# A change to a kernel

A Trainium2 kernel in raw Bass. Each change is traced through the code before it is run; then its result is given, and at the end why.

## The inputs

The reference program's inputs, by name, type and shape:

~~~text
L0_attn_x: float32 [2, 1024, 512]
L0_attn_Wq: float32 [512, 512]
L0_attn_bq: float32 [512]
L0_attn_Wk: float32 [512, 512]
L0_attn_bk: float32 [512]
L0_attn_Wv: float32 [512, 512]
L0_attn_bv: float32 [512]
L0_attn_Wo: float32 [512, 512]
L0_attn_bo: float32 [512]
L0_ffn_gate_w: float32 [1792, 512]
L0_ffn_gate_su: float32 [1792, 4]
L0_ffn_gate_sv: float32 [4, 512]
L0_ffn_up_w: float32 [1792, 512]
L0_ffn_up_su: float32 [1792, 4]
L0_ffn_up_sv: float32 [4, 512]
L0_ffn_down_w: float32 [512, 1792]
L0_ffn_down_su: float32 [512, 4]
L0_ffn_down_sv: float32 [4, 1792]
L1_attn_in_proj_w: float32 [10304, 512]
L1_attn_conv_weight: float32 [6144, 4]
L1_attn_conv_bias: float32 [6144]
L1_attn_dt_bias: float32 [64]
L1_attn_A_log: float32 [64]
L1_attn_D: float32 [64]
L1_attn_norm_weight: float32 [4096]
L1_attn_out_proj_w: float32 [512, 4096]
L1_ffn_w_gate_up: float32 [2752, 512]
L1_ffn_w_down: float32 [512, 1376]
~~~

## The kernel

This version passes the check below. Parts that the changes do not touch are left out, as marked.

~~~python
from contextlib import ExitStack
import concourse.bass as bass
from concourse import mybir
ALU = mybir.AluOpType
ACT = mybir.ActivationFunctionType
AX = mybir.AxisListType
F32 = mybir.dt.float32
F32R = mybir.dt.float32r
BF16 = mybir.dt.bfloat16
B, L, D = 2, 1024, 512
P = 128
TT = L // P
KT = D // P
HALF = 512
EPS = 1e-5
NEG = -1e30
AH, HD = 32, 16
QUAD = 4
NQ = AH // QUAD
VW = HD + 1
ROWS = 3 * HD
NF0 = 1792 // P
NF1 = (1376 + P - 1) // P
RANK = 4
STACK_AT = (0, 32, 64)
STACK = STACK_AT[-1] + RANK
MH, MP, MN, MG, MK = 64, 64, 128, 8, 4
HPG = MH // MG
GI = HPG * MP
XT = GI // P
CT = XT + 2
UNITS = 2 * MG
CPH = HALF // P
PROJ_AT = [(0, 1), (2,), (3, 4), (5,)]
SPLIT_AT = {1: (0, 1), 2: (2,), 3: (3, 4), 4: (5,)}
# ... lines 36 to 41 stand in the diff
def build(nc, x, w_attn, qk_bias, bv, bo, w_ffn0, lr0, lr0_const, w_ffn1,
          w_mamba, w_dt, conv_par, dt_bias, a_log, d_skip, out):
    ctx = ExitStack()
    with ctx:
        def sb(name, shape, dt=F32, stack=ctx):
            return stack.enter_context(nc.sbuf_tensor(name, shape, dt))
        def sem(name):
            return ctx.enter_context(nc.semaphore(name))
        banks = ctx.enter_context(nc.psum_tensor("banks", [P, 8, HALF], F32))
        bank = [banks[:, i, :] for i in range(8)]
        X = sb("X", [P, TT, D])
        Y = sb("Y", [P, TT, D])
        xhi = sb("xhi", [P, KT, L], F32R)
        xlo = sb("xlo", [P, KT, L], F32R)
# ... lines 56 to 58 left out
        after = sb("after", [P, P])
        after_r = sb("after_r", [P, P], F32R)
        quarter = sb("quarter", [P, P])
        half_neg = sb("half_neg", [P, TT])
        stats = sb("stats", [P, 2, TT, 6])
        mv = sb("mv", [P, 2, TT, 2])
        var_eps = sb("var_eps", [P, 2, TT])
        neg_mean = sb("neg_mean", [P, 2, TT])
        rstd = sb("rstd", [P, 2, TT])
        shift = sb("shift", [P, 2, TT])
        with ExitStack() as s:
            sb("under_xn", [P, XN_AT], stack=s)
            xn = sb("xn", [P, 2, D], stack=s)
        with ExitStack() as s:
            sb("under_x_next", [P, TT * AH * VW], stack=s)
            x_next = sb("x_next", [P, TT, D], stack=s)
        with ExitStack() as s:
            V = sb("V", [P, TT, AH, VW], stack=s)
            with ExitStack() as s2:
                stack_q = [sb("stack_q0", [P, QUAD, L], F32R, stack=s2)]
                stack_k = [sb("stack_k0", [P, QUAD, L], F32R, stack=s2)]
                part_hi = [sb("part_hi", [P, 2, L], F32R, stack=s2)[:]]
                part_lo = [sb("part_lo", [P, 2, L], F32R, stack=s2)[:]]
                wqk_raw = sb("wqk_raw", [P, 2, D], stack=s2)
                wqk_hi = sb("wqk_hi", [P, 2, D], F32R, stack=s2)
                wqk_lo = sb("wqk_lo", [P, 2, D], F32R, stack=s2)
                qk_b = sb("qk_b", [P, 2, 2], stack=s2)
                probs = [sb(f"probs{i}", [P, QUAD, HALF], stack=s2) for i in range(2)]
# ... lines 87 to 91 left out
                ot = sb("ot", [P, HALF], stack=s2)
                mask_qk = sb("mask_qk", [P, HALF], stack=s2)
# ... lines 94 to 97 left out
                with ExitStack() as s3:
                    wv_raw = sb("wv_raw", [P, KT, D], stack=s3)
                    wv_hi = sb("wv_hi", [P, KT, D], F32R, stack=s3)
                    wv_lo = sb("wv_lo", [P, KT, D], F32R, stack=s3)
                    bv_sb = sb("bv_sb", [P, D], stack=s3)
                with ExitStack() as s3:
                    stack_q.append(sb("stack_q1", [P, QUAD, L], F32R, stack=s3))
                    stack_k.append(sb("stack_k1", [P, QUAD, L], F32R, stack=s3))
        with ExitStack() as s:
            sb("under_values", [P, TT, AH, VW], stack=s)
            wo_raw = sb("wo_raw", [P, KT, D], stack=s)
            wo_hi = sb("wo_hi", [P, KT, D], F32R, stack=s)
            wo_lo = sb("wo_lo", [P, KT, D], F32R, stack=s)
# ... lines 111 to 127 stand in the diff
            wdt_lo = sb("wdt_lo", [P, KT, MH], F32R, stack=s)
            dtb = sb("dtb", [P, MH], stack=s)
            alog = sb("alog", [P, MH], stack=s)
            neg_a = sb("neg_a", [P, MH], stack=s)
            dsk = sb("dsk", [P, MH], stack=s)
        with ExitStack() as s:
            EC, WE, ED, DTH, AHI, ALO = range(6)
            tab = sb("tab", [P, 6, TT, MH], stack=s)
            d_half = sb("d_half", [P, MH], stack=s)
            with ExitStack() as s2:
                cpar = sb("cpar", [P, CT * (MK + 1) + XT], stack=s2)
                m_raw = sb("m_raw", [P, 2, D], stack=s2)
                wx_hi = sb("wx_hi", [P, CT, D], F32R, stack=s2)
                wx_lo = sb("wx_lo", [P, CT, D], F32R, stack=s2)
                wg_hi = sb("wg_hi", [P, KT, D], F32R, stack=s2)
                wg_lo = sb("wg_lo", [P, KT, D], F32R, stack=s2)
                wy_hi = sb("wy_hi", [P, XT, D], F32R, stack=s2)
                wy_lo = sb("wy_lo", [P, XT, D], F32R, stack=s2)
                gt = sb("gt", [P, 6, TT, HPG], stack=s2)
                gd = sb("gd", [P, 2, HPG], stack=s2)
                xbc = [sb(f"xbc{i}", [P, CT, HALF], stack=s2) for i in range(2)]
                carry = sb("carry", [P, CT, MK - 1], stack=s2)
                conv = [sb(f"conv{i}", [P, HALF], stack=s2) for i in range(2)]
                with ExitStack() as s3:
                    dt_turned = sb("dt_turned", [MH, L], stack=s3)
                    dt_in = sb("dt_in", [P, TT, MH], stack=s3)
                    dt_abs = sb("dt_abs", [P, TT, MH], stack=s3)
                    dt_sp = sb("dt_sp", [P, TT, MH], stack=s3)
                    a_all = sb("a_all", [P, TT, MH], stack=s3)
                    a_r = sb("a_r", [P, TT, MH], F32R, stack=s3)
# ... lines 158 to 171 left out
                yt_hi = sb("yt_hi", [P, XT, P], F32R, stack=s2)
                yt_lo = sb("yt_lo", [P, XT, P], F32R, stack=s2)
# ... lines 174 to 176 left out
        x_in = [sem("x_in0"), sem("x_in1")]
# ... lines 178 to 188 left out
        stacked = [[[sem(f"stacked{buf}_{par}_{h}") for h in range(QUAD)] for par in range(2)] for buf in range(2)]
# ... lines 190 to 196 left out
        F = [{n: sem(f"{n}_{i}") for n in (
            "raw_in0", "raw_in1", "lr_const", "lr_zero", "lr_ready", "lr_done", "weff", "w_ready", "g_done", "u_done", "sg_done",
# ... lines 199 to 206 left out
        proj_done, gate_done = sem("proj_done"), sem("gate_done")
# ... lines 208 to 224 left out
        def held(eng, semaphore, value):
            eng.wait_ge(semaphore, value)
            eng.sem_inc(held_waits, 1)
        def leave(eng, b, phase):
            eng.drain().then_inc(phase_end, 1)
        def enter(eng, b, phase):
            held(eng, phase_end, START + b * (5 * PHASES) + 5 * phase)
        STEPS = [(s, (j,)) for s in range(2) for j in range(CPH * (s + 1))]
        PIECES = [(h, i, s, min((i + 1) * P - s * HALF, HALF), s == i // CPH)
                  for h in range(QUAD) for i in range(TT) for s in range(i // CPH + 1)]
        NS, NP = len(STEPS), len(PIECES)
        def blocks(n):
            s, keys = STEPS[n]
            at, out = 0, []
            for j in keys:
                lo = max(j * P - s * HALF, 0)
                out.append((j, lo, at, HALF - lo))
                at += HALF - lo
# ... lines 243 to 247 left out
        def attention_order():
            pieces = [(t, n) for t in range(NQ) for n in range(NP)]
            def some(count):
                for _ in range(count):
# ... lines 252 to 326 left out
                bank_of[use[:3]], before[use[:3]] = k, last.get(k)
                last[k] = release(use)
                if not main:
                    first_scores = dict(last)
            return bank_of, before, first_scores
        RING_BANK, BEFORE, FIRST_SCORES = ring_banks()
        FREE_COUNTS = {"part_lo_ready": (part_lo_ready, 16), "mt_ready": (mt_ready, NQ), "ring_free": (ring_free, FREE)}
        def g_place(n, t, s):
            if t < 2:
                return s * 2 + t
# ... lines 337 to 344 stand in the diff
            return m_raw if e_in_row == 3 and h == 0 else xn
        def m_uses(last):
            uses = []
            for c in range(TT):
                s = c // CPH
                if not (last and s == 1):
                    uses += [("proj", s * CT + ft) for ft in PROJ_AT[c % CPH]]
                uses.append(("gate", c))
            return uses
        @block.sync
        def _(sp):
# ... lines 356 to 360 left out
            with sp.Fori(0, B) as b:
                enter(sp, b, ATT)
                def load_qk(f):
                    if f > 0:
                        held(sp, wqk_ready, b * 8 + 2 * f)
                    if f > 1:
                        held(sp, part_lo_ready, b * 16 + 4 * (f - 1))
# ... lines 368 to 370 left out
                def stack(t):
                    f, par = t // 2, t % 2
                    held(sp, part_hi_ready, b * 16 + 4 * f + 4)
                    held(sp, part_lo_ready, b * 16 + 4 * f + 4)
                    if t >= 4:
                        held(sp, pv_done, b * (NQ * NS) + (t - 3) * NS)
# ... lines 377 to 384 left out
                def put_maxima(t):
                    held(sp, mt_ready, b * NQ + t + 1)
# ... lines 387 to 403 left out
                held(sp, v_used, b + 1)
# ... lines 405 to 408 left out
                for t in range(1, NQ):
# ... lines 410 to 412 left out
                    if t + 3 == NQ - 1:
                        for par in range(2):
                            for h in range(QUAD):
                                held(sp, stacked[1][par][h], (b + 1) * (2 * STACKED))
                        for h in range(2):
                            sp.dma_start(X[:, h * CPH:(h + 1) * CPH, :], x_half(b, h)).then_inc(x_kept[h], 16)
                held(sp, pv_done, b * (NQ * NS) + (NQ - 2) * NS)
                sp.dma_start(wo_raw[:], w_attn[3 * KT:4 * KT].rearrange("n p c -> p n c")).then_inc(wo_in, 16)
                sp.dma_start(bo_sb[:], bo).then_inc(wo_in, 16)
                leave(sp, b, ATT)
# ... lines 423 to 444 stand in the diff
                    if n % 2:
                        load(n // 2, 0)
                held(sp, F[0]["lr_zero"], b + 1)
                for at in STACK_AT:
                    sp.dma_start(lrc_raw[at:at + RANK, :], lr0_const).then_inc(F[0]["lr_const"], 16)
                ffn_loads(0, w_ffn0, NF0, True)
                enter(sp, b, FFN0)
                for dst, src in ((wdt_raw[:], w_dt), (dtb[:], dt_bias), (alog[:], a_log), (dsk[:], d_skip)):
                    sp.dma_start(dst, src).then_inc(dt_w_in, 16)
                sp.dma_start(cpar[:], conv_par[0]).then_inc(cpar_in, 16)
                def m_load(g, at, use, first=False):
                    if not first:
                        held(sp, m_split, b * (MG * W_PER_G) + use - 1)
# ... lines 458 to 460 left out
                leave(sp, b, FFN0)
                enter(sp, b, STEPS_DT)
                for n in range(2, CT):
                    m_load(0, n, n)
                leave(sp, b, STEPS_DT)
                def m_group(g, last):
                    for n in range(CT, W_PER_G):
                        m_load(g, n, g * W_PER_G + n)
                    if not last:
                        for n in range(CT - 1):
                            m_load(g + 1, n, g * W_PER_G + (W_PER_G + n))
                        held(sp, conv_ready, b * PROJ_PER_B + g * (2 * CT) + 2 * CT)
                        held(sp, m_split, b * (MG * W_PER_G) + g * W_PER_G + W_PER_G)
                        sp.dma_start(cpar[:], conv_par[g + 1]).then_inc(cpar_in, 16)
                        m_load(g + 1, CT - 1, g * W_PER_G + (W_PER_G + CT - 1))
# ... lines 476 to 483 stand in the diff
                sp.wait_ge(out_done[h], START + B * 16)
        @block.tensor
        def _(pe):
            pe.wait_ge(consts_ready, 1)
            def three(dst, a_hi, a_lo, w_hi, w_lo, kt, first, last):
                pe.matmul(dst, a_hi(kt), w_hi(kt), start=first, stop=False)
                pe.matmul(dst, a_lo(kt), w_hi(kt), start=False, stop=False)
                return pe.matmul(dst, a_hi(kt), w_lo(kt), start=False, stop=last)
            def tokens(dst, i, w_hi, w_lo, cols=None):
# ... lines 493 to 497 left out
            def features(dst, w_hi, w_lo, s):
                tok = slice(s * HALF, (s + 1) * HALF)
# ... lines 500 to 515 left out
            def factor(b, n, p, par, m, first=False):
                f = F[0]
# ... lines 518 to 522 left out
                    pe.wait_ge(f["weff"], (b * n + t) * 3 + m - 1)
                if m < 2:
                    for k in range(KT):
                        r = pe.matmul(dst[:, k * P:(k + 1) * P],
                                      f_lrc[:, m * D + k * P:m * D + (k + 1) * P],
                                      f_lr[par][:, m * P:(m + 1) * P], start=True, stop=True,
                                      skip_group_check=True)
                else:
                    r = pe.matmul(dst[:], f_lr[par][:, 2 * P:3 * P], f_lrc[:, 2 * D:3 * D],
                                  start=True, stop=True)
# ... lines 533 to 541 stand in the diff
                        pe.wait_ge(f["hf_done"], b * n * 2 + (g_place(n, t - 1, s) + 1))
# ... lines 543 to 553 stand in the diff
                    for i in (i, i + 1):
                        place = t * TT + i if middle else dn_place(n, t, i)
                        if middle or place >= 2:
                            pe.wait_ge(f["dn_used"], b * n * TT + (place - 1))
                        tok = slice(i * P, (i + 1) * P)
                        three(bank[6 + i % 2][:], lambda k: h_hi[par][:, tok], lambda k: h_lo[par][:, tok],
                              lambda k: f_hi[par][:, 2, :], lambda k: f_lo[par][:, 2, :], 0, True, True
                              ).then_inc(f["dn_done"], 1)
                def step(p, par, middle=True):
                    t = p * 2 + par
                    for q in range(4):
                        if lowrank and q < 3:
                            factor(b, n, p + 1, par, q)
                        (gate if q % 2 == 0 else up)(t + 1, 1 - par, q // 2, middle)
                        down(t, par, 2 * q, middle)
# ... lines 569 to 638 left out
            with pe.Fori(0, B) as b:
                normed(b * 4, 1)
                enter(pe, b, ATT)
# ... lines 642 to 646 left out
                for what, *arg in ORDER:
                    use = (what, *arg[:2])
                    if what == "proj":
                        f, use_f, part = arg
                        which, tok = use_f // 2, slice(use_f % 2 * HALF, (use_f % 2 + 1) * HALF)
# ... lines 652 to 667 left out
                    elif what == "piece":
                        t, n = arg
                        h, i, s, cols, _ = PIECES[n]
# ... lines 671 to 674 left out
                        pe.matmul(bank[RING_BANK[use]][:, 0:cols], stack_q[buf][base:base + ROWS, h, i * P:(i + 1) * P],
                                  stack_k[buf][base:base + ROWS, h, s * HALF:s * HALF + cols],
# ... lines 677 to 683 left out
                    elif what == "score":
# ... lines 685 to 696 left out
                        for j, lo, at, w in blocks(n):
                            r = pe.matmul(bank[h][:, at:at + w],
                                          stack_k[buf][base:base + ROWS + 2, h, j * P:(j + 1) * P],
                                          stack_q[buf][base:base + ROWS + 2, h, s * HALF + lo:(s + 1) * HALF],
# ... lines 701 to 703 left out
                    elif what == "values":
# ... lines 705 to 709 left out
                        for p in range(2):
                            if keys[-1] * P >= s * HALF:
# ... lines 712 to 714 left out
                        for j, lo, at, w in blocks(n):
                            for h in range(QUAD):
                                r = pe.matmul(bank[6][32 * h:32 * h + VW, lo:HALF], V[:, j, QUAD * t + h, :],
# ... lines 718 to 728 left out
                leave(pe, b, ATT)
                enter(pe, b, PROJ)
# ... lines 731 to 748 left out
                leave(pe, b, PROJ)
                pe.wait_ge(F[0]["weff"], b * NF0 * 3 + 6)
# ... lines 751 to 753 left out
                leave(pe, b, FFN0)
                enter(pe, b, STEPS_DT)
                def steps_in(s):
                    tok = slice(s * HALF, (s + 1) * HALF)
                    for kt in range(KT):
                        r = three(bank[6 + s][0:MH, :], lambda k: wdt_hi[:, k, :], lambda k: wdt_lo[:, k, :],
                                  lambda k: xhi[:, k, tok], lambda k: xlo[:, k, tok], kt, kt == 0, kt == KT - 1)
                    r.then_inc(dt_turned_mm, 1)
                def steps_turn(s):
                    held(pe, dt_turned_ready, b * 2 + s + 1)
                    for i in half(s):
                        pe.transpose(bank[3][:, i * MH:(i + 1) * MH], dt_turned[:, i * P:(i + 1) * P],
                                     ident[0:MH, 0:MH]).then_inc(dt_mm, 1)
# ... lines 767 to 771 left out
                def project(g, s, ft):
                    pe.wait_ge(m_split, b * (MG * W_PER_G) + g * W_PER_G + (ft + 1))
                    features(bank[ft % 2][:], wx_hi[:, ft, :], wx_lo[:, ft, :], s).then_inc(proj_done, 1)
                def bank_read(g, at, uses):
                    if at < 2:
                        pe.wait_ge(conv_ready, b * PROJ_PER_B + CT + g * (2 * CT))
# ... lines 778 to 780 left out
                    if kind == "proj":
                        pe.wait_ge(conv_ready, b * PROJ_PER_B + CT + g * (2 * CT) + (n + 1))
# ... lines 783 to 794 left out
                def turn_out(it, k):
# ... lines 796 to 799 left out
                    if k == XT - 1:
                        r.then_inc(yt_done, 1)
                def turn_x(it, c, k):
# ... lines 803 to 806 left out
                    if k == XT - 1:
# ... lines 808 to 830 left out
                def m_group(g, first, last):
# ... lines 832 to 834 left out
                    for c in range(TT):
# ... lines 836 to 838 left out
                        if c % CPH == 0:
                            pe.wait_ge(xbc_ready, b * PROJ_PER_B + g * (2 * CT) + (s * CT + CT))
                        if c % CPH == 0 or first and c == 1:
                            pe.wait_ge(yt_ready, START + (it if start else it - 1))
                            for k in range(XT):
# ... lines 844 to 848 left out
                        pe.transpose(bank[3][:, 0:P], xbc[s][:, XT, ck], ident[:])
                        pe.matmul(bank[3][:, P:2 * P], xbc[s][:, XT, ck], xbc[s][:, XT + 1, ck],
                                  start=True, stop=True, skip_group_check=True).then_inc(bc_done, 1)
                        turning = {} if start else {8 + k: lambda k=k: turn_out(it - 1, k) for k in range(XT)}
                        while uses[at][0] == "proj":
# ... lines 854 to 858 left out
                            tok = slice(half_ * HALF, (half_ + 1) * HALF)
                            wide(bank[at % 2][:], lambda k: wx_hi[:, ft, k * P:(k + 1) * P],
                                 lambda k: wx_lo[:, ft, k * P:(k + 1) * P],
                                 lambda k: xhi[:, k, tok], lambda k: xlo[:, k, tok], {"done": proj_done, **turning})
# ... lines 863 to 866 left out
                        if c:
                            pe.wait_ge(state_ready, sm + c)
                            pe.matmul(bank[6][:], xbc[s][:, XT + 1, ck], state[:], start=True, stop=True
                                      ).then_inc(inter_done, 1)
                        def out_ahead():
# ... lines 872 to 875 left out
                            project_out(it - 1, {2 + 2 * k: lambda k=k: turn_x(it + 1, c + 1, k) for k in range(XT)}
# ... lines 877 to 899 left out
                for ft in range(CT):
                    if ft == 1:
                        steps_turn(0)
                    if ft >= 2:
                        pe.wait_ge(conv_ready, b * PROJ_PER_B + ft - 1)
# ... lines 905 to 911 left out
                    if ft == 4:
                        decay_sums()
                        leave(pe, b, STEPS_DT)
                pe.wait_ge(dt_exp, b * 3 + 3)
                enter(pe, b, MAMBA)
# ... lines 917 to 923 left out
                for k in range(XT):
# ... lines 925 to 928 left out
                leave(pe, b, MAMBA)
                enter(pe, b, FFN1)
                ffn(b, 1, NF1, False)
                leave(pe, b, FFN1)
        @block.scalar
        def _(act):
# ... lines 935 to 943 left out
            def normed_x(e, e_in_row, tiles):
                src = x_next if e_in_row == 0 else X
                last = tiles[0]
                for i in (*tiles, None):
                    if i is not None:
                        dst = xn_of(e_in_row, i // CPH)
                        if i % CPH == 0:
                            act.wait_ge(rstd_ready[PRE], e * 2 + i // CPH + 1)
                        if i >= 2:
                            act.wait_ge(xt_done, e * TT + i - 1)
                        act.activation(dst[:, i % 2, :], src[:, i, :], ACT.Identity, scale=rstd[:, PRE, i:i + 1],
                                       bias=shift[:, PRE, i:i + 1]).then_inc(xn_ready, 1)
                    if i != tiles[0]:
                        act.wait_ge(xt_done, e * TT + last + 1)
                        act.copy(xhi[:, :, last * P:(last + 1) * P], turned(bank[4 + last % 2])).then_inc(xt_hi, 1)
# ... lines 959 to 964 stand in the diff
                    act.activation(sg[:, s, :], bank[2 * s], ACT.Silu).then_inc(f["sg_done"], 1)
                def hidden_hi(t, par, s, middle=False):
                    place = t * 2 + s if middle else g_place(n, t, s)
                    act.wait_ge(f["hf_done"], b * n * 2 + (place + 1))
                    if middle or t > 1:
                        act.wait_ge(f["dn_done"], b * n * TT + (t - 2) * TT + (s + 1) * CPH)
                    act.copy(h_hi[par][:, s * HALF:(s + 1) * HALF], hf[:, s, :]).then_inc(f["hi_done"], 1)
                e, e_in_row = (b * 4 + 1, 1) if i == 0 else (b * 4 + 3, 3)
                normed_y(e - 1, half(1))
# ... lines 974 to 1011 left out
            with act.Fori(0, B) as b:
                enter(act, b, ATT)
                for what, *arg in ORDER:
                    if what == "proj_hi":
# ... lines 1016 to 1027 left out
                        act.activation(part_hi[f][:, which, s * HALF:(s + 1) * HALF], bank[RING_BANK["proj", f, use]],
                                       ACT.Identity, bias=qk_b[:, f % 2, which:which + 1]).then_inc(part_hi_ready, 1)
                    elif what == "score" and arg[2] % 2:
                        t, n, p = arg[0], arg[1], arg[2] // 2
                        w = sum(width for _, _, _, width in blocks(n))
# ... lines 1033 to 1042 left out
                leave(act, b, ATT)
                enter(act, b, PROJ)
# ... lines 1045 to 1047 left out
                leave(act, b, PROJ)
# ... lines 1049 to 1051 left out
                leave(act, b, FFN0)
                normed_x(b * 4 + 2, 2, half(0))
                enter(act, b, STEPS_DT)
                def split_hi(dst, n, g):
                    act.wait_ge(m_raw_in[n % 2], (b * (MG * W_PER_G // 2) + g * (W_PER_G // 2) + n // 2) * 16 + 16)
                    raw = m_raw[:, n % 2, :]
                    if n >= CT + KT:
                        col = CT * (MK + 1) + (n - CT - KT)
                        act.activation(raw, raw, ACT.Copy, scale=cpar[:, col:col + 1])
                        act.drain()
                    act.copy(dst, raw).then_inc(m_hi, 1)
                def before_conv(src, pi, n, s, first=False):
                    ft, par = n % CT, n % 2
                    act.wait_ge(proj_done, pi + 1)
                    if not first:
                        act.wait_ge(xbc_ready, pi - 1)
                    if not s:
                        act.copy(carry[:, ft, :], src[:, HALF - MK + 1:HALF])
                    o = ft * (MK + 1)
                    act.activation(conv[par][:], src, ACT.Identity, scale=cpar[:, o + MK - 1:o + MK],
                                   bias=cpar[:, o + MK:o + MK + 1]).then_inc(pre_ready, 1)
# ... lines 1073 to 1084 left out
                def m_group(g, first, last):
                    uses = m_uses(last)
                    at = 0
                    p0 = b * PROJ_PER_B + g * (2 * CT) + CT
                    def more_splits(c):
# ... lines 1090 to 1092 left out
                        if c == 1:
                            for k in range(2, XT):
                                split_hi(wy_hi[:, k, :], CT + KT + k, g)
                    for c in range(TT):
# ... lines 1097 to 1107 left out
                        while uses[at][0] == "proj":
                            n = uses[at][1]
                            if n == CT:
                                held(act, cpar_in, (b * MG + g + 2) * 16)
# ... lines 1112 to 1146 left out
                        if not last:
# ... lines 1148 to 1150 left out
                            for ft in SPLIT_AT.get(c, ()):
                                act.wait_ge(proj_done, b * PROJ_PER_B + g * (2 * CT) + (CT + ft + 1))
                                split_hi(wx_hi[:, ft, :], ft, g + 1)
                def first_conv(n):
                    before_conv(bank[n % 2], b * PROJ_PER_B + n, n, 0, n < 2)
                def first_tanh(n):
                    conv_tanh(b * PROJ_PER_B + n, n, 0)
                act.wait_ge(dt_w_in, (b + 1) * 64)
                act.activation(neg_a[:], alog[:], ACT.Exp)
                held(act, cpar_in, (b * MG + 1) * 16)
# ... lines 1161 to 1187 left out
                leave(act, b, STEPS_DT)
# ... lines 1189 to 1193 left out
                enter(act, b, MAMBA)
# ... lines 1195 to 1201 left out
                leave(act, b, MAMBA)
                enter(act, b, FFN1)
                ffn(b, 1, NF1)
                leave(act, b, FFN1)
# ... lines 1206 to 1212 left out
        def _(dve):
# ... lines 1214 to 1232 left out
                    dve.wait_ge(x_added, START + (e * TT + i + 1))
                    stats_of(PRE, X, i)
                moments(PRE, h)
            def norm_lo(e, tiles):
                for i in tiles:
                    dve.wait_ge(xt_hi, e * TT + i + 1)
                    dve.tensor_tensor(xlo[:, :, i * P:(i + 1) * P], bank[4 + i % 2].rearrange("p (k t) -> p k t", t=P),
                                      xhi[:, :, i * P:(i + 1) * P].bitcast(F32), ALU.subtract).then_inc(xt_free, 1)
            def add_y(e, tiles):
                for i in tiles:
# ... lines 1243 to 1255 stand in the diff
                    dve.wait_ge(f["sg_done"], it + 1)
                    dve.wait_ge(f["u_done"], it + 1)
                    dve.tensor_tensor(hf[:, s, :], sg[:, s, :], bank[2 * s + 1], ALU.mult).then_inc(f["hf_done"], 1)
                def hidden_lo(t, par, s, middle=False):
                    it = b * n * 2 + (t * 2 + s if middle else g_place(n, t, s))
                    dve.wait_ge(f["hi_done"], it + 1)
                    cols = slice(s * HALF, (s + 1) * HALF)
                    dve.tensor_tensor(h_lo[par][:, cols], hf[:, s, :], h_hi[par][:, cols].bitcast(F32),
                                      ALU.subtract).then_inc(f["h_ready"], 1)
                def gather(t, i, middle=False):
                    for i in (i, i + 1):
                        dve.wait_ge(f["dn_done"], b * n * TT + (t * TT + i if middle else dn_place(n, t, i)) + 1)
                        if not middle and t == 0:
# ... lines 1269 to 1272 left out
                def step(p, par, middle=True):
                    t = p * 2 + par
                    for q in range(4):
                        if lowrank and q < 3:
                            scale(b, n, p + 1, par, q)
                        if q % 2:
                            hidden(t + 1, 1 - par, q // 2, middle)
                        gather(t, 2 * q, middle)
                        if q % 2:
                            hidden_lo(t + 1, 1 - par, q // 2, middle)
# ... lines 1283 to 1361 left out
            with dve.Fori(0, B) as b:
                enter(dve, b, ATT)
                dve.memset(bank[6], 0.0).then_inc(o_zero, 1)
                dve.memset(V[:, :, :, HD:VW], 1.0)
                held(dve, mask_built, b + 1)
                for what, *arg in ORDER:
                    if what == "proj_lo":
                        f, use = arg
                        which, cols = use // 2, slice(use % 2 * HALF, (use % 2 + 1) * HALF)
# ... lines 1371 to 1385 left out
                    elif what == "piece":
# ... lines 1387 to 1390 left out
                        if diag:
                            held(dve, ring_done, done)
                            dve.tensor_tensor_reduce(out=src, in0=src, in1=mask_qk[:, HALF - cols:HALF], scale=1.0,
# ... lines 1394 to 1430 left out
                leave(dve, b, ATT)
                enter(dve, b, PROJ)
# ... lines 1433 to 1452 left out
                leave(dve, b, PROJ)
                norm_lo(b * 4 + 1, half(0))
                ffn(b, 0, NF0, True)
                leave(dve, b, FFN0)
                norm_lo(b * 4 + 2, half(0))
                moments_y(1)
                enter(dve, b, STEPS_DT)
                def by_token(par_tile):
                    return par_tile[:].unsqueeze(1).broadcast_to([P, TT, MH])
                dve.wait_ge(dt_w_in, (b + 1) * 64)
                dve.tensor_scalar(d_half[:], dsk[:], 0.5, None, ALU.mult)
                def convolve(src, pi, n, s):
                    ft, par = n % CT, n % 2
                    dve.wait_ge(pre_ready, pi + 1)
                    for k in range(MK - 1):
                        lag, o = MK - 1 - k, ft * (MK + 1) + k
                        if s:
                            head = conv[par][:, 0:lag]
                            dve.scalar_tensor_tensor(out=head, in0=carry[:, ft, k:MK - 1], scalar=cpar[:, o:o + 1],
                                                     in1=head, op0=ALU.mult, op1=ALU.add)
                        rest = conv[par][:, lag:HALF]
                        r = dve.scalar_tensor_tensor(out=rest, in0=src[:, 0:HALF - lag], scalar=cpar[:, o:o + 1],
                                                     in1=rest, op0=ALU.mult, op1=ALU.add)
                        if k < MK - 2:
# ... lines 1477 to 1508 left out
                def m_group(g, first, last):
                    uses = m_uses(last)
                    at = 0
                    p0 = b * PROJ_PER_B + g * (2 * CT) + CT
# ... lines 1513 to 1574 left out
                def steps_copy(s):
                    dve.wait_ge(dt_turned_mm, b * 2 + s + 1)
                    dve.tensor_copy(dt_turned[:, s * HALF:(s + 1) * HALF], bank[6 + s][0:MH, :]
                                    ).then_inc(dt_turned_ready, 1)
                def first_conv(n):
                    convolve(bank[n % 2], b * PROJ_PER_B + n, n, 0)
                def first_silu(n):
                    twice_silu(b * PROJ_PER_B + n, n, 0)
# ... lines 1583 to 1591 left out
                dve.tensor_tensor(dt_in[:], bank[3].rearrange("p (c h) -> p c h", h=MH), by_token(dtb), ALU.add
# ... lines 1593 to 1615 left out
                leave(dve, b, STEPS_DT)
# ... lines 1617 to 1621 left out
                enter(dve, b, MAMBA)
                held(dve, m_zero, b + 1)
# ... lines 1624 to 1631 left out
                leave(dve, b, MAMBA)
                moments_y(1, (TT - 1,))
                enter(dve, b, FFN1)
                ffn(b, 1, NF1, False)
                leave(dve, b, FFN1)
# ... lines 1637 to 1640 left out
        def _(pool):
# ... lines 1642 to 1658 left out
            def split(hi, lo, raw):
                pool.tensor_scalar(hi, raw, 1.0, 1.0, ALU.mult, ALU.mult)
                pool.drain()
                return pool.tensor_tensor(lo, raw, hi.bitcast(F32), ALU.subtract)
# ... lines 1663 to 1673 left out
            def factor_tile(b, n, p, par):
                f = F[0]
                held(pool, f[f"raw_in{par}"], (b * ((n + 1 - par) // 2) + p) * 64 + 64)
# ... lines 1677 to 1682 left out
            def first_factors(b, n):
                f = F[0]
                for raw in (lrc_raw, *lr_raw):
                    pool.memset(raw[:], 0.0)
                pool.drain().then_inc(f["lr_zero"], 1)
                held(pool, f["lr_const"], b * 48 + 48)
                pool.tensor_scalar(f_lrc[:], lrc_raw[:], 1.0, 1.0, ALU.mult, ALU.mult)
                pool.drain()
                low = slice(STACK_AT[2], STACK_AT[2] + RANK)
                pool.tensor_tensor(f_lrc[low, :], lrc_raw[low, :], f_lrc[low, :].bitcast(F32), ALU.subtract)
                pool.drain()
                for par in range(2):
# ... lines 1695 to 1700 stand in the diff
                        held(pool, f["weff"], t * 3 + (m + 1))
                    elif m == 0:
                        held(pool, f[f"raw_in{par}"], (b * ((n + 1 - par) // 2) + p) * 16 + 16)
                    split(f_hi[par][:, m, :], f_lo[par][:, m, :], f_raw[par][:, m, :]).then_inc(f["w_ready"], 1)
                def split_tile(p, par, read=None):
                    t = p * 2 + par
                    for m in range(3):
                        if m == 0:
                            held(pool, f["u_done"], b * n * 2 + (t * 2 - 2 if read is None else read))
                        if m == 2:
# ... lines 1711 to 1727 stand in the diff
                if lowrank:
                    factor_tile(b, n, 1, 1)
                for par in range(2):
                    split_tile(1, par, g_place(n, par, 1) + 1)
                    if lowrank:
                        factor_tile(b, n, 2, par)
                with pool.Fori(2, n // 2 - 1) as p:
                    for par in range(2):
                        split_tile(p, par)
                        if lowrank:
# ... lines 1738 to 1740 left out
                if i == 0:
                    held(pool, dt_w_in, (b + 1) * 64)
                    split(wdt_hi[:], wdt_lo[:], wdt_raw[:]).then_inc(dt_w_ready, 1)
# ... lines 1744 to 1747 left out
            with pool.Fori(0, B) as b:
                enter(pool, b, ATT)
                pool.memset(mask_qk[:], 0.0)
                pool.drain()
                pool.affine_select(out=mask_qk[:, HALF - P:HALF], in_=mask_qk[:, HALF - P:HALF],
                                   compare_op=ALU.is_ge, fill=NEG, base=0, pattern=[[-1, P]],
                                   channel_multiplier=1).then_inc(mask_built, 1)
                for what, *arg in ORDER:
                    if what == "proj" and arg[1:] == [0, 0]:
                        f = arg[0]
                        held(pool, wqk_in, (b * (NQ // 2) + f + 1) * 32)
                        if f > 0:
                            held(pool, ring_done, b * RING + RING_ENDS.index(("proj", f - 1, 3)) + 1)
                        split(wqk_hi[:], wqk_lo[:], wqk_raw[:]).then_inc(wqk_ready, 2)
                    elif what == "values_in" and arg == [0]:
                        held(pool, wv_in, b * 32 + 32)
                        split(wv_hi[:], wv_lo[:], wv_raw[:]).then_inc(wv_ready, 1)
                    elif what == "score" and arg[2] % 2:
                        t, n, p = arg[0], arg[1], arg[2] // 2
                        for j, lo, at, w in blocks(n):
                            if j * P < STEPS[n][0] * HALF:
                                continue
                            if at == 0:
                                held(pool, exp_done[p], START + b * (NQ * NS) + (t * NS + n) + 1)
# ... lines 1772 to 1775 left out
                        if (t, n, p) == (NQ - 1, NS // 2, 0):
                            held(pool, wo_in, b * 32 + 32)
                            split(wo_hi[:], wo_lo[:], wo_raw[:]).then_inc(wo_ready, 1)
                leave(pool, b, ATT)
                enter(pool, b, PROJ)
                leave(pool, b, PROJ)
# ... lines 1782 to 1789 left out
                leave(pool, b, FFN0)
                enter(pool, b, STEPS_DT)
                leave(pool, b, STEPS_DT)
                def split_lo(hi, lo, n, g):
                    pool.wait_ge(m_hi, b * (MG * W_PER_G) + g * W_PER_G + (n + 1))
                    pool.tensor_tensor(lo, m_raw[:, n % 2, :], hi.bitcast(F32), ALU.subtract).then_inc(m_split, 1)
                def decay_terms(c, it):
                    held(pool, d_done, START + it)
# ... lines 1798 to 1806 left out
                def m_group(g, first, last):
                    sm = (b * MG + g) * (TT - 1)
                    for c in range(TT):
# ... lines 1810 to 1820 left out
                        if c == 1:
                            for k in range(2, XT):
# ... lines 1823 to 1826 left out
                        if c < TT - 1:
# ... lines 1828 to 1832 left out
                            if c == CPH - 1:
                                held(pool, gt_ready, (b * MG + g) * 2 + 2)
                            decay_terms(c + 1, it + 1)
                        elif not last:
                            held(pool, gt_ready, (b * MG + g) * 2 + 3)
# ... lines 1838 to 1840 left out
                        held(pool, ss_ready, START + it + 1)
# ... lines 1842 to 1861 left out
                        root(PRE, b * 4 + 2, 1)
                    split_lo(wx_hi[:, ft, :], wx_lo[:, ft, :], ft, 0)
                held(pool, x_added, START + (b * 4 + 2) * TT)
                pool.memset(Y[:, TT - 1, :], 0.0).then_inc(m_zero, 1)
                for k in range(KT):
                    split_lo(wg_hi[:, k, :], wg_lo[:, k, :], CT + k, 0)
                enter(pool, b, MAMBA)
                held(pool, gt_ready, b * (2 * MG) + 1)
                decay_terms(0, b * (MG * TT))
                m_group(0, True, False)
# ... lines 1872 to 1877 stand in the diff
                ffn(b, 1, NF1, False)
                root(PRE, b * 4 + 4, 0)
                root(PRE, b * 4 + 4, 1)
                root(POST, b * 4 + 3, 0)
                leave(pool, b, FFN1)
                root(POST, b * 4 + 3, 1)
def kernel(**inputs):
    import numpy as np
    import concourse.bacc as bacc
    from concourse.bass_utils import run_bass_kernel_spmd as run
# ... lines 1888 to 1898 left out
    qk = np.stack([wq, wk], 1).reshape(2 * KT, P, D)
# ... lines 1900 to 1913 left out
    arrays["w_ffn1"] = np.stack([by_out(rows(gate_up[:half], NF1 * P)), by_out(rows(gate_up[half:], NF1 * P)),
                                 by_in(rows(a["L1_ffn_w_down"].T, NF1 * P).T)], 1)
    inner, gn = MH * MP, MG * MN
    proj = a["L1_attn_in_proj_w"]
    def channels(v):
        rest = v.shape[1:]
        return np.concatenate([v[:inner].reshape(MG, XT, P, *rest), v[inner:inner + gn].reshape(MG, 1, P, *rest),
                               v[inner + gn:].reshape(MG, 1, P, *rest)], 1)
    xbc_w = channels(proj[inner:2 * inner + 2 * gn])
    arrays["w_mamba"] = np.concatenate([
        by_out(xbc_w.reshape(-1, D)).reshape(MG, CT, P, D),
        proj[:inner].reshape(MG, GI, KT, P).transpose(0, 2, 3, 1),
        a["L1_attn_out_proj_w"].T.reshape(MG, XT, P, D)], 1)
    arrays["w_dt"] = proj[-MH:].T.reshape(KT, P, MH).transpose(1, 0, 2)
    taps = np.concatenate([channels(a["L1_attn_conv_weight"]), channels(a["L1_attn_conv_bias"][:, None])], 3)
    arrays["conv_par"] = np.concatenate([taps.transpose(0, 2, 1, 3).reshape(MG, P, CT * (MK + 1)),
                                         a["L1_attn_norm_weight"].reshape(MG, XT, P).transpose(0, 2, 1)], 2)
# ... lines 1931 to 1939 left out
    args["out"] = nc.dram_tensor("out_y", (B, L, D), F32, kind="ExternalOutput").ap()
# ... lines 1941 to 1943 left out
~~~

## The check

Each version is built for the chip and then run in the instruction-level simulator with its race detector on. The run must end, and the outputs must be finite and agree with the reference within bounds. A version can fail by a data race, a semaphore race, a deadlock, NaN or inf, wrong values, a read of memory that it has not written, or a refusal by the build. The simulator fills memory that was never written with NaN and refuses most reads of bytes that still belong to an earlier tile. The race detector takes semaphore waits and drains, with what follows from them, as order. Queue order serves between TensorE's matmuls and transposes, except in the row-tile case below; on another engine it does not order a compute instruction's write after an earlier compute instruction's read, whatever the distance. It also counts as data races, when nothing orders them, two engines on one PSUM bank and 32-partition quadrant, reads included; two matmuls from different row tiles of one tiling mode into one bank and quadrant; and two Pool instructions in which different Q7 cores both read or both write the same 16 partitions, the cores being counted from each operand's start partition. A wait on an engine's compute instruction covers its earlier compute instructions. Most reads of SBUF or PSUM bytes last written under another tensor's name are refused, padding included.

## Change 1, to the kernel above

~~~diff
--- before.py
+++ after.py
@@ -36,6 +36,8 @@
 W_PER_G = CT + KT + XT
 PROJ_PER_B = 2 * CT * MG
 XN_AT = 33752
+WX_AT = 6 * TT * MH + MH + CT * (MK + 1) + XT + 2 * D
+H1_AT = 20736
 START = 1
 ATT, PROJ, FFN0, STEPS_DT, MAMBA, FFN1, PHASES = range(7)
 POST, PRE = range(2)
@@ -111,17 +113,28 @@
             bo_sb = sb("bo_sb", [P, D], stack=s)
         with ExitStack() as s:
             sb("under_ffn", [P, TT * AH * VW + 3 * KT * D + D], stack=s)
-            f_raw = [sb(f"f_raw{i}", [P, 3, D], stack=s) for i in range(2)]
-            f_hi = [sb(f"f_hi{i}", [P, 3, D], F32R, stack=s) for i in range(2)]
-            f_lo = [sb(f"f_lo{i}", [P, 3, D], F32R, stack=s) for i in range(2)]
+            wf0 = [[sb(f"{n}{i}", [P, 3, D], dt, stack=s) for i in range(2)]
+                   for n, dt in (("f_raw", F32), ("f_hi", F32R), ("f_lo", F32R))]
             lr_raw = [sb(f"lr_raw{i}", [STACK, 3 * P], stack=s) for i in range(2)]
             lrc_raw = sb("lrc_raw", [STACK, 3 * D], stack=s)
             f_lr = [sb(f"f_lr{i}", [STACK, 3 * P], F32R, stack=s) for i in range(2)]
             f_lrc = sb("f_lrc", [STACK, 3 * D], F32R, stack=s)
-            sg = sb("sg", [P, 2, HALF], stack=s)
-            hf = sb("hf", [P, 2, HALF], stack=s)
-            h_hi = [sb(f"h_hi{i}", [P, L], F32R, stack=s) for i in range(2)]
-            h_lo = [sb(f"h_lo{i}", [P, L], F32R, stack=s) for i in range(2)]
+            acts0 = (sb("sg0", [P, 2, HALF], stack=s), sb("hf0", [P, 2, HALF], stack=s),
+                     [sb(f"h_hi0_{i}", [P, L], F32R, stack=s) for i in range(2)],
+                     [sb(f"h_lo0_{i}", [P, L], F32R, stack=s) for i in range(2)])
+        with ExitStack() as s:
+            sb("under_next_1", [P, WX_AT], stack=s)
+            next_raw, next_hi, next_lo = (sb(f"next_{n}", [P, 3, D], dt, stack=s)
+                                          for n, dt in (("raw", F32), ("hi", F32R), ("lo", F32R)))
+            next_raw_1 = sb("next_raw_1", [P, 3, D], stack=s)
+            wf1 = [[next_raw, next_raw_1], [next_hi, sb("f_hi1_1", [P, 3, D], F32R, stack=s)],
+                   [next_lo, sb("f_lo1_1", [P, 3, D], F32R, stack=s)]]
+            sg1, hf1 = (sb(n, [P, 2, HALF], stack=s) for n in ("sg1", "hf1"))
+        with ExitStack() as s:
+            sb("under_h_1", [P, H1_AT], stack=s)
+            acts1 = (sg1, hf1, [sb(f"h_hi1_{i}", [P, L], F32R, stack=s) for i in range(2)],
+                     [sb(f"h_lo1_{i}", [P, L], F32R, stack=s) for i in range(2)])
+        FFN_WEIGHTS, FFN_ACTS = (wf0, wf1), (acts0, acts1)
         with ExitStack() as s:
             wdt_raw = sb("wdt_raw", [P, KT, MH], stack=s)
             wdt_hi = sb("wdt_hi", [P, KT, MH], F32R, stack=s)
@@ -337,8 +350,8 @@
             return 2 * t + s if t < n - 2 else 2 * (n - 2) + s * 2 + t - (n - 2)
         def dn_place(n, t, i):
             return t * TT + i if t < n - 2 else (n - 2) * TT + i // CPH * TT + (t - (n - 2)) * CPH + i % CPH
-        def w_place(t, m):
-            return t * 3 + m if t > 1 else (2 * t + m if m < 2 else 4 + t)
+        def w_place(i, t, m):
+            return t * 3 + m if t > 1 or i == 1 else (2 * t + m if m < 2 else 4 + t)
         def half(h):
             return range(h * CPH, (h + 1) * CPH)
         def xn_of(e_in_row, h):
@@ -423,22 +436,24 @@
                 enter(sp, b, PROJ)
                 leave(sp, b, PROJ)
                 def ffn_loads(i, w, n, lowrank):
-                    f = F[i]
+                    f, raw = F[i], FFN_WEIGHTS[i][0]
                     def load(p, par, first=False, split=None):
                         t = p * 2 + par
                         if not first:
                             held(sp, f["w_ready"], (b * n + t) * 3 - 3 if split is None else b * n * 3 + split)
-                        sp.dma_start(f_raw[par][:], w[t].rearrange("m p c -> p m c")).then_inc(f[f"raw_in{par}"], 16)
+                        sp.dma_start(raw[par][:], w[t].rearrange("m p c -> p m c")).then_inc(f[f"raw_in{par}"], 16)
                         if lowrank:
                             for at in STACK_AT:
                                 sp.dma_start(lr_raw[par][at:at + RANK, :], lr0[t]).then_inc(f[f"raw_in{par}"], 16)
                     load(0, 0, True)
                     load(0, 1, True)
                     if i == 1:
+                        leave(sp, b, MAMBA)
+                        enter(sp, b, FFN1)
                         for h in range(2):
                             sp.dma_start(x_next[:, h * CPH:(h + 1) * CPH, :], x_half(B - 1, h)).then_inc(x_in[h], 16)
                     for par in range(2):
-                        load(1, par, split=w_place(par, 2) + 1)
+                        load(1, par, split=w_place(i, par, 2) + 1)
                     with sp.Fori(2, n // 2) as p:
                         for par in range(2):
                             load(p, par)
@@ -476,8 +491,7 @@
                 with sp.Fori(0, MG - 1) as g:
                     m_group(g, False)
                 m_group(MG - 1, True)
-                leave(sp, b, MAMBA)
-                enter(sp, b, FFN1)
+                held(sp, proj_done, (b + 1) * PROJ_PER_B)
                 ffn_loads(1, w_ffn1, NF1, False)
                 leave(sp, b, FFN1)
             for h in range(2):
@@ -533,9 +547,11 @@
                 r.then_inc(f["lr_done"], 1)
             def ffn(b, i, n, lowrank):
                 f = F[i]
+                _, f_hi, f_lo = FFN_WEIGHTS[i]
+                _, _, h_hi, h_lo = FFN_ACTS[i]
                 def gate(t, par, s, middle=False):
                     if s == 0 or not middle:
-                        pe.wait_ge(f["w_ready"], b * n * 3 + ((t * 3 if middle else w_place(t, 0)) + 1))
+                        pe.wait_ge(f["w_ready"], b * n * 3 + ((t * 3 if middle else w_place(i, t, 0)) + 1))
                     if middle:
                         pe.wait_ge(f["hf_done"], b * n * 2 + (t * 2 + s - 1))
                     elif t > 0:
@@ -543,11 +559,11 @@
                     features(bank[2 * s][:], f_hi[par][:, 0, :], f_lo[par][:, 0, :], s).then_inc(f["g_done"], 1)
                 def up(t, par, s, middle=False):
                     if s == 0 or not middle:
-                        pe.wait_ge(f["w_ready"], b * n * 3 + ((t * 3 + 1 if middle else w_place(t, 1)) + 1))
+                        pe.wait_ge(f["w_ready"], b * n * 3 + ((t * 3 + 1 if middle else w_place(i, t, 1)) + 1))
                     features(bank[2 * s + 1][:], f_hi[par][:, 1, :], f_lo[par][:, 1, :], s).then_inc(f["u_done"], 1)
                 def down(t, par, i, middle=False):
                     if i == 0:
-                        pe.wait_ge(f["w_ready"], b * n * 3 + ((t * 3 + 2 if middle else w_place(t, 2)) + 1))
+                        pe.wait_ge(f["w_ready"], b * n * 3 + ((t * 3 + 2 if middle else w_place(i, t, 2)) + 1))
                     if i % CPH == 0:
                         place = t * 2 + i // CPH if middle else g_place(n, t, i // CPH)
                         pe.wait_ge(f["h_ready"], b * n * 2 + (place + 1))
@@ -959,6 +975,7 @@
                     last = i
             def ffn(b, i, n):
                 f = F[i]
+                sg, hf, h_hi, _ = FFN_ACTS[i]
                 def gated(t, s, middle=False):
                     place = t * 2 + s if middle else g_place(n, t, s)
                     act.wait_ge(f["g_done"], b * n * 2 + (place + 1))
@@ -1243,13 +1260,14 @@
                     dve.wait_ge(y_normed, e * TT + i + 1)
                     dve.tensor_tensor(X[:, i, :], X[:, i, :], Y[:, i, :], ALU.add).then_inc(x_added, 1)
             def scale(b, n, p, par, m):
-                f = F[0]
+                f, f_raw = F[0], FFN_WEIGHTS[0][0]
                 it = (b * n + p * 2 + par) * 3 + m
                 dve.wait_ge(f["lr_done"], it + 1)
                 dve.tensor_tensor(f_raw[par][:, m, :], f_raw[par][:, m, :], bank[4 + (3 * par + m) % 2],
                                   ALU.mult).then_inc(f["weff"], 1)
             def ffn(b, i, n, lowrank):
                 f = F[i]
+                sg, hf, h_hi, h_lo = FFN_ACTS[i]
                 def hidden(t, par, s, middle=False):
                     it = b * n * 2 + (t * 2 + s if middle else g_place(n, t, s))
                     dve.drain()
@@ -1695,6 +1713,7 @@
                     factor_tile(b, n, 0, par)
             def ffn(b, i, n, lowrank):
                 f = F[i]
+                f_raw, f_hi, f_lo = FFN_WEIGHTS[i]
                 def split_one(p, par, m):
                     t = b * n + p * 2 + par
                     if lowrank:
@@ -1711,17 +1730,16 @@
                             held(pool, f["dn_done"], b * n * TT + (t * TT - TT))
                         split_one(p, par, m)
                 e = b * 4 + 1 if i == 0 else b * 4 + 3
-                split_one(0, 0, 0)
                 if i == 0:
+                    split_one(0, 0, 0)
                     root(PRE, e, 0)
                     split_one(0, 0, 1)
                     root(POST, e - 1, 1)
-                else:
-                    split_one(0, 0, 1)
                 split_one(0, 1, 0)
                 root(PRE, e, 1)
                 split_one(0, 1, 1)
-                split_one(0, 0, 2)
+                if i == 0:
+                    split_one(0, 0, 2)
                 if lowrank:
                     factor_tile(b, n, 1, 0)
                 split_one(0, 1, 2)
@@ -1872,6 +1890,10 @@
                 with pool.Fori(1, MG - 1) as g:
                     m_group(g, False, False)
                 m_group(MG - 1, False, True)
+                f = F[1]
+                held(pool, f["raw_in0"], b * ((NF1 + 1) // 2) * 16 + 16)
+                for m in range(3):
+                    split(*(w[0][:, m, :] for w in (wf1[1], wf1[2], wf1[0]))).then_inc(f["w_ready"], 1)
                 leave(pool, b, MAMBA)
                 root(POST, b * 4 + 2, 1)
                 enter(pool, b, FFN1)
~~~

### Trace

1. Diff inventory:
- New constants `WX_AT` and `H1_AT`.
- FFN buffers are split in two: `wf0`/`acts0` at the old offset, and `wf1`/`acts1` at new offsets under `under_next_1` and `under_h_1`.
- `w_place` takes `i`, changing the `w_ready` counts of FFN1.
- `ffn_loads(1, ...)` now starts inside MAMBA behind `held(sp, proj_done, (b + 1) * PROJ_PER_B)`. `leave`/`enter` move between the first two loads and the `x_next` DMAs.
- PE, Activation, DVE and Pool `ffn` take their buffers by `i`.
- Pool splits FFN1's tile 0 (m = 0, 1, 2) before `leave(pool, b, MAMBA)`, and its FFN1 opening skips tile 0.

2. Layout in floats per partition, from the common base of the sibling stacks. XT = 4, CT = 6. `WX_AT` = 3072 + 64 + 34 + 1024 = 4194. `cpar` has 136 bytes, so if tensors are padded to 32 bytes `m_raw` ends at 4200, and 4194 also rounds to 4200. Without padding both are 4194. Either way `next_raw` starts where `wx_hi` does. Taking 4200:
- `next_raw` 4200–5736 and `next_hi` 5736–7272, together exactly `wx_hi`.
- `next_lo` 7272–8808 and `next_raw_1` 8808–10344, together exactly `wx_lo`.
- `f_hi1_1` 10344–11880, `f_lo1_1` 11880–13416, `sg1` 13416–14440, `hf1` 14440–15464, over the `wg` and `wy` weights.
- `acts1` h tensors from 20736 to 24832, inside `xbc0` and `xbc1`.

3. Can `next_raw` and `next_raw_1` be loaded while `wx_hi`/`wx_lo` are still read? PROJ_PER_B = 2 * 6 * 8 = 96, and SP waits for `proj_done` 96 at b = 0 and 192 at b = 1. The increments sit on the projection matmuls themselves, the readers of `wx_*`. No split into `wx_*` is issued for a ninth group, because it stands under `if not last`. The last projection is complete, and so are the splits it waited for. The early load is closed by `proj_done`.

4. Does Pool's early split see complete bytes? It waits for `raw_in0` at `b * ((NF1 + 1) // 2) * 16 + 16`. NF1 = 11, so even tiles number 6: 16 at b = 0, 112 at b = 1. Six loads per row of 16 each agree. Its outputs `next_hi` and `next_lo` lie in `wx_hi` and `wx_lo`, freed by the same `proj_done` wait of SP, which precedes the DMA that raised `raw_in0`. `split` drains between writing hi and reading it. The split is closed.

5. Do the `w_ready` counts match? The FFN1 order is tile 0 m = 0, 1, 2, then (1,0), (1,1), (1,2). `w_place(1, t, m)` = 3t + m gives places 0 to 5. The loads of pair 1 wait for `w_place(1, 0, 2) + 1` = 3 and `w_place(1, 1, 2) + 1` = 6: raw tile 0 is consumed after 3, raw tile 1 after 6. For i = 0 the old formula stands with the old order. The counts agree for both.

6. Do the `acts1` and remaining weight buffers meet MAMBA readers? `f_hi1_1`, `f_lo1_1`, `sg1`, `hf1` and the h tensors are written after each engine's `enter(..., FFN1)`, which waits for five `phase_end` increments following drains. `xn_of` sends e_in_row 3, half 0 to `m_raw`, which ends where `next_raw` begins, so there is no overlap. `xn` at 33752 is far above 24832. These uses are ordered.

7. What else lives at low offsets during FFN1? `x_next` is allocated with `sb("under_x_next", [P, TT * AH * VW], stack=s)`, from the same base. TT * AH * VW = 8 * 32 * 17 = 4352, and `x_next` has 8 * 512 = 4096 floats, hence 4352–8448. The old FFN area started at 4352 + 6144 + 512 = 11008, above it. Does the new area stay clear? No: `x_next` covers most of `next_raw` (4352–5736), all of `next_hi` (5736–7272) and 1176 floats of `next_lo` (7272–8448). A few floats of padding cannot change this.

8. Is `x_next` dead while these are live? In `ffn_loads` with i = 1, after `enter(sp, b, FFN1)`, SP issues `sp.dma_start(x_next[:, h * CPH:(h + 1) * CPH, :], x_half(B - 1, h))` for both halves. Half 0 writes 4352–6400, half 1 6400–8448. Pool has already put tile 0's split weights in `next_hi` and `next_lo` before leaving MAMBA. PE then runs `features(bank[2 * s][:], f_hi[par][:, 0, :], ...)` with `f_hi[0]` = `next_hi`, reading 5736–6248 first, behind `w_ready` ≥ 1, which was met in MAMBA. PE's printed `gate` has no wait on `x_in`, and the phase barrier precedes the DMA rather than following it. The DMA write and the matmul read are therefore unordered on the same bytes.

9. Could a later access close the pair? SP next issues `load(1, 0)` into `next_raw` after `w_ready` ≥ 3, already true, so it does not wait for `x_in`. The Trainium skill's DMA page says that two DMAs on one queue are not ordered in completion and that the completion semaphore is the available order. Two DMA writes thus meet on 4352–5736 with nothing between them. Pool's later splits into `next_hi` and `next_lo` also overwrite `x_next`, which `normed_x` reads for the next row via `src = x_next if e_in_row == 0 else X`. The overlap is present at b = 0 and needs no rare timing.

10. Weighing: steps 3 to 6 close the early prefetch, counts and activations. The `x_next` overlap is certain on every schedule. It should surface as a race between the `x_next` DMA and either the next raw DMA or the first gate matmuls. A refused read of bytes under another tensor's name would be a second-place outcome, with wrong weights behind that. The forecast is a data race in the first FFN1.

Verdict before the run: it fails with a data race (chance of passing: 3 in 100).

### Result

The version failed with a data race.

~~~text
RaceCondition: Single-core race (core 0)
READ(next_hi) without proper synchronization with prior op WRITE(x_next) that updates x_in0 to 32, but this READ only waited on x_in0 >= 16. The prior op is SDMA packets on HWDGE queue of SP (qSPDynamicHW) engines 0,1,2,3,4,5,6,7,8,9,10,11,12,13,14,15 (#417 on engine 0).
Prior Instruction I-828 :  SP DMACopy out=[dt.float32@x_next_set:[[4096, 128], [512, 4], [1, 512]]] in=[dt.float32@in_x_set+524288:[[512, 128], [65536, 4], [1, 512]]] queue=qSPDynamicHW mode=Copy oob_is_err=True cce_op=AluOpType.bypass single_packet=False ant_dge_precooked=True  update:S[x_in0]+=16
Current Instruction I-8434 :  PE Matmult wait:S[w_ready_1]>=R[PE_tmp_8431] out=[dt.float32@banks_set:[[4096, 128], [1, 512]]] in=[dt.float32r@xhi_set:[[4096, 128], [1, 512]], dt.float32r@next_hi_set:[[1536, 128], [1, 128]]] start_tensor_calc=True stop_tensor_calc=False tile_size=(128, 128) tile_position=(0, 0) 
~~~

## Trying a fix

Steps 7 and 8 found it: the DMA raising `x_in0` to 32 writes `x_next` half 0, 4352–6400, over `next_hi`, 5736–7272, which PE reads having waited only for 16. `x_next` moves under `probs`; `H1_AT` drops to 15464, leaving that space free in FFN1.

~~~diff
--- before.py
+++ after.py
@@ -38,5 +38,5 @@
 XN_AT = 33752
 WX_AT = 6 * TT * MH + MH + CT * (MK + 1) + XT + 2 * D
-H1_AT = 20736
+H1_AT = 15464
 START = 1
 ATT, PROJ, FFN0, STEPS_DT, MAMBA, FFN1, PHASES = range(7)
@@ -73,5 +73,5 @@
             xn = sb("xn", [P, 2, D], stack=s)
         with ExitStack() as s:
-            sb("under_x_next", [P, TT * AH * VW], stack=s)
+            sb("under_x_next", [P, TT * AH * VW + 2 * QUAD * L + 4 * L + 6 * D + 4], stack=s)
             x_next = sb("x_next", [P, TT, D], stack=s)
         with ExitStack() as s:
~~~

The `h` tensors take 15464–19560 and `x_next` takes 19720–23816 with padding, so nothing live in FFN1 overlaps. The latter is exactly where both `probs` tiles lie, whose first writes likely follow the projections and hence the last reads of `x_next`. The old `xbc` tenants end before `enter(sp, b, FFN1)`. The main risk is an early write to `probs` in left-out lines, or a second fault in the early split. Chance of passing: 80 in 100.

The patched version passed the check.

The run confirms that the moved layout passes the check; it was not run on a chip. The patch cures the fault by giving the buffers separate bytes, adds no wait, and keeps the early load and split. It gives up most of the `h` tensors' place over `xbc`: only 18936 to 19560, the start of `xbc0`, is still shared. That `probs` is first written after the last reads of `x_next` was a guess at left-out lines, which the pass supports. No run tested either hunk alone.

## Why change 1 failed

Tensors of sibling stacks share bytes, so their live ranges must be kept apart, by layout or by an order such as a completed wait or an explicit drain gives. That rule follows from the code's allocation and from the check's notion of order. The same DMA stood in the passing kernel, where the FFN weights began at 4352 + 6144 + 512 = 11008, above the end of `x_next`. A chip would be harmed, since the code lets input data land over split weights (not run on a chip).

The trace in hindsight. The forecast was right. Steps 7 and 8 decided it. Step 9's second pair, the `x_next` DMA against `load(1, 0)` into `next_raw`, shares 4352 to 5736 in the failing version and was not reported; the patched version does not have it, since `x_next` starts at about 19720. The pass also fits steps 3 to 6, which closed the prefetch, the counts and the activations. Step 2 placed the h tensors at 20736, and the patched version moves them down to 15464, still behind the same `enter(..., FFN1)`.

To carry over. When buffers move to a new offset in overlaid memory, compare their ranges with every tensor of the sibling stacks that is live in the same phase, including ones the diff leaves alone. Two tensors that are live at the same time need separate bytes, and no wait replaces that. Where one follows the other, look for the order that puts the first write of the later one after the last use of the earlier one.
